# A change to a kernel

A Trainium2 kernel in raw Bass. Each change is traced through the code before it is run; then its result is given, and at the end why.

## The inputs

From the reference program:

~~~python
kernel_name = 'mk_decoder_postln_d2_seqx_r4_39d455'
~~~

The reference program's inputs, by name, type and shape:

~~~text
x: float32 [8, 256, 256]
ctx_768: float32 [8, 77, 192]
L0_attn_W_in: float32 [1024, 256]
L0_attn_conv_w: float32 [512, 4]
L0_attn_conv_b: float32 [512]
L0_attn_W_xproj: float32 [544, 512]
L0_attn_D: float32 [512]
L0_attn_W_out: float32 [256, 512]
L0_xattn_Wq: float32 [256, 1024]
L0_xattn_Wk: float32 [192, 1024]
L0_xattn_Wv: float32 [192, 1024]
L0_xattn_Wo: float32 [1024, 256]
L0_xattn_bo: float32 [256]
L0_ffn_w12: float32 [8, 512, 256]
L0_ffn_w3: float32 [8, 256, 256]
L0_ffn_shared_w1: float32 [1024, 256]
L0_ffn_shared_w2: float32 [1024, 256]
L0_ffn_shared_w3: float32 [256, 1024]
L0_ffn_router_w: float32 [8, 256]
L0_ffn_expert_bias: float32 [8]
L1_attn_w_qkv: float32 [768, 256]
L1_attn_w_out: float32 [256, 256]
L1_attn_b_out: float32 [256]
L1_xattn_Wq: float32 [256, 1024]
L1_xattn_Wk: float32 [192, 1024]
L1_xattn_Wv: float32 [192, 1024]
L1_xattn_Wo: float32 [1024, 256]
L1_xattn_bo: float32 [256]
L1_ffn_g_info: float32 [12, 2, 256]
L1_ffn_W_qkv: float32 [256, 768]
L1_ffn_W_proj: float32 [256, 256]
L1_ffn_b_proj: float32 [256]
~~~

## The kernel

This version passes the check below. Parts that the changes do not touch are left out, as marked.

~~~python
from contextlib import ExitStack
from itertools import chain
import numpy as np
import concourse.bass as bass
from concourse import mybir
F32 = mybir.dt.float32
F32R = mybir.dt.float32r
BF16 = mybir.dt.bfloat16
F16 = mybir.dt.float16
U32 = mybir.dt.uint32
LIFT = float(10 * np.log(2.0))
ALU = mybir.AluOpType
# ... lines 13 to 15 left out
P = 128
B, S, D, CK, CD = 8, 256, 256, 77, 192
H = 16
NE = 8
REG = 5
# ... lines 21 to 27 stand in the diff
LAY1F = [("wkv", 3072), ("bao", 256), ("bo", 256), ("fb", 256), ("g", 256)]
LAYR = [("rw", 16), ("rb", 8)]
LAYC = [("ident", 128), ("ones", 128), ("ropec", 32), ("ropes", 32), ("tri", 64), ("vm", 16), ("vmi", 16), ("half", 32), ("lift", 1),
        ("upper", 128), ("k256", 8), ("iota", 23)]
NS = 4
NU = NE + NS
NT = 23
# ... lines 35 to 38 left out
    at, out = 0, {}
# ... lines 40 to 43 left out
P0, N0 = places(LAY0)
# ... lines 45 to 53 left out
    def at(self, *step):
        return self.sem, self.value[step]
    def up(self, *step):
        self.n += 1
        assert self.value[step] == self.n, (step, self.n)
        return self.sem
class Stream:
    pass
# ... lines 62 to 67 left out
def cols(t, *idx):
    return tuple(v[idx] for v in t)
def mm3(pe, o, l, r, start, stop):
    pe.matmul(o, l[0], r[0], start=start, stop=False)
    pe.matmul(o, l[0], r[1], start=False, stop=False)
    return pe.matmul(o, l[1], r[0], start=False, stop=stop)
def pause(n):
    for _ in range(n):
        yield
def in_turn(first, second, steps, after):
    done, live = 0, True
    for j in range(4 * steps + 1):
        while live and done < steps * (j // steps) + after[j % steps]:
            live = next(first, first) is not first
            done += 1
        next(second, None)
    for _ in chain(first, second):
        pass
# ... lines 86 to 94 left out
def together(gens):
    for _ in beside(gens):
        pass
def program(nc, x_in, ctx_in, w0_in, w0f_in, wu_in, wr_in, w1_in, w1f_in, const_in, out, keep, xs, ys):
    es = ExitStack()
    with es:
        def sb(name, n, dt=F32, scope=es):
            return scope.enter_context(nc.sbuf_tensor(name, [P, n], dt))
        def sem(name):
            return es.enter_context(nc.semaphore(name))
# ... lines 105 to 119 left out
        streams = []
        for i in range(2):
# ... lines 122 to 124 left out
            st.ps = es.enter_context(nc.psum_tensor(f"ps{i}", [P, 2048], F32))
# ... lines 126 to 132 left out
        def bank(st, i, n=512):
            return st.ps[:, 512 * i:512 * i + n]
# ... lines 135 to 137 left out
        w0, w0_raw = weights("w0", N0, ph1)
# ... lines 139 to 146 left out
        for st in streams:
# ... lines 148 to 179 left out
        w0_lo_v = Signal(sem("w0_lo_v"), [("win",), ("wz",)])
# ... lines 181 to 185 left out
        gate_pe = Signal(sem("gate_pe"), [*[("sc", q) for q in range(4)], ("turned",), ("slots",)])
        gate_act = Signal(sem("gate_act"), [("th", q) for q in range(4)])
        gate_dve = Signal(sem("gate_dve"), [("x",), ("sc",), ("v",), *[(f"{w}{q}",) for q in range(4) for w in ("c", "t", "a", "r")], ("M",), ("four",),
# ... lines 189 to 192 left out
        pick = Signal(sem("choose"), [(k,) for k in range(12)])
        pick_pe = Signal(sem("choose_pe"), [("rows",), ("all",)])
# ... lines 195 to 239 left out
        MOE = [(n, k) for n in range(NS) for k in range(2)]
# ... lines 241 to 260 left out
        r_pe = Signal(sem("r_pe"), [("xT", 0), ("xT", 1), *routed(("h1", 0), ("h2", 0), ("xT", 2), ("dn", -1)), ("dn", NT - 1)])
        r_act = Signal(sem("r_act"), [("w", 0), ("xT", 0), ("xT", 1), ("w", 1), ("w", 2), *routed(("silu", 0), ("hi", 0), ("xT", 2), ("w", 3))])
        r_dve = Signal(sem("r_dve"), [("w", 0), ("xT", 0), ("xT", 1), ("w", 1), ("w", 2), *routed(("h", 0), ("lo", 0), ("xT", 2), ("y", -1), ("w", 3)), ("y", NT - 1)])
        r_pool = Signal(sem("r_pool"), [("w", j) for j in TILES])
        for st in streams:
            i, bs = st.i, st.batches
            st.l0_pe = Signal(sem(f"l0_pe{i}"), steps(["xT", "xb", "z", "proj", "bc", "y"], bs))
            st.l0_act = Signal(sem(f"l0_act{i}"), steps(["xT", "xb", "z", "xc", "xr", "B", "abs", "exp", "ln", "y"], bs))
            st.l0_dve = Signal(sem(f"l0_dve{i}"), steps(["z0", "xT", *CONV, "xr", "Bc", "g", "sp", "dl", "yf", "y", *LN], bs))
# ... lines 270 to 277 left out
            st.moe_act = Signal(sem(f"moe_act{i}"), [(b, "xT") for b in bs] + [(*t, s) for t in MOE for s in ("silu", "hi")])
# ... lines 279 to 367 left out
        counts, slot, picked = rt[:, 512:648], rt[:, 648:776], rt[:, 776:904]
# ... lines 369 to 390 left out
        def ln_room(st, room=None):
# ... lines 392 to 399 left out
        def last_x0(eng):
            for st in streams:
                eng.wait_ge(*st.x_dve[0].at(st.batches[-1], "ln"))
        def last_moe(eng):
            eng.wait_ge(*r_pe.at("dn", NT - 1))
            for st in streams:
                eng.wait_ge(*st.n_dve.at(st.batches[0], "ln"))
            eng.wait_ge(*w1s["lo"].at("wp"))
        def last_x1(eng):
            for st in streams:
                eng.wait_ge(*st.x_pe[1].at(st.batches[-1], "y"))
        def last_q(eng):
            for st in streams:
                eng.wait_ge(*st.q_dve.at(st.batches[-1], "sim"))
                eng.wait_ge(*st.q_act.at(st.batches[-1], "c2"))
                eng.wait_ge(*st.q_pool.at(st.batches[-1], "bias"))
# ... lines 416 to 418 left out
        def _(sp):
# ... lines 420 to 429 left out
            sp.dma_start(ctxT[:, 0:3 * B * CP], ctx_in).then_inc(d_ctx, 16)
# ... lines 431 to 453 left out
            sp.wait_ge(*gate_dve.at("idx"))
# ... lines 455 to 505 left out
            for n in range(3):
                for st in streams:
                    b = st.batches[n]
                    sp.wait_ge(*st.f_dve.at(b, "v"))
                    sp.dma_start(f_views(st, b).rawf, keep[b + 2]).then_inc(d_raw[st.i], 16)
            for n in range(4):
                for st in streams:
                    b = st.batches[n]
# ... lines 514 to 518 left out
        def _(pe):
# ... lines 520 to 538 left out
            def l0(st, b):
# ... lines 540 to 547 left out
                pe.wait_ge(*w0_lo_v.at("win"))
                for c in range(4):
                    for k in range(2):
                        m = mm3(pe, st.ps[:, 1024 + c * 256:1280 + c * 256], cols(v.win, A, k, slice(c * 128, (c + 1) * 128)), cols(xT, A, k), k == 0, k == 1)
                m.then_inc(sig.up(b, "xb"), 1)
                yield
                pe.wait_ge(*w0_lo_v.at("wz"))
                for c in range(4):
                    for k in range(2):
                        m = mm3(pe, st.ps[:, c * 256:256 + c * 256], cols(v.wz, A, k, slice(c * 128, (c + 1) * 128)), cols(xT, A, k), k == 0, k == 1)
                m.then_inc(sig.up(b, "z"), 1)
                yield
                pe.wait_ge(*st.l0_dve.at(b, "xr"))
                pe.wait_ge(*st.l0_act.at(b, "z"))
# ... lines 562 to 572 stand in the diff
                pe.matmul(st.ps[:, 0:256], ones[0:16, :], v.Bc[0:16, :], start=True, stop=True).then_inc(sig.up(b, "bc"), 1)
                yield
                if b < 2:
# ... lines 576 to 590 left out
                pe.wait_ge(*w0_lo_p.at("wout"))
                for j in range(2):
                    for k in range(4):
                        m = mm3(pe, bank(st, 3)[:, j * 256:(j + 1) * 256], cols(v.yr, A, k, slice(j * 128, (j + 1) * 128)), cols(v.wout, A, k), k == 0, k == 3)
                m.then_inc(sig.up(b, "y"), 1)
            def xattn(st, b, L):
# ... lines 597 to 599 left out
                if not L:
                    pe.wait_ge(*w0_lo_p.at("wo"))
# ... lines 602 to 615 left out
                for i in range(2):
                    if i:
                        yield
                    for c in range(4):
                        for k in range(2):
                            m = mm3(pe, pair(st, i)[:, c * 256:(c + 1) * 256], cols(v.wq, A, k, slice((4 * i + c) * 128, (4 * i + c + 1) * 128)), cols(xT, A, k), k == 0, k == 1)
# ... lines 622 to 647 left out
                for g in G4:
# ... lines 649 to 652 left out
                    elif g == 2:
# ... lines 654 to 658 left out
                    if g:
                        if g == 1:
                            pe.wait_ge(*dve_.at(b, "u3"))
                        elif g == 3:
# ... lines 663 to 669 left out
                for c in range(8):
# ... lines 671 to 673 left out
                    for j in range(2):
                        m = mm3(pe, bank(st, j)[:, 0:256], cols(v.OT, A, c, slice(j * 128, (j + 1) * 128)), cols(v.wo, A, c), c == 0, c == 7)
                m.then_inc(sig.up(b, "y"), 1)
            def x0_all(st):
                for b in st.batches:
# ... lines 679 to 684 left out
            together([x0_all(st) for st in streams])
            last_x0(pe)
            def route(st):
                for b in st.batches:
# ... lines 689 to 692 left out
            together([route(st) for st in streams])
            for st in streams:
                pe.wait_ge(*st.moe_dve.at(st.batches[-1], "xT"))
            pe.wait_ge(*rw["lo"].at("rw"))
            for q in range(4):
                for k in range(2):
                    m = mm3(pe, bank(streams[q // 2], 2 + q % 2)[0:8, :], cols(rw2, A, k), tuple(w[:, k, 512 * q:512 * (q + 1)] for w in xTall), k == 0, k == 1)
                m.then_inc(gate_pe.up("sc", q), 1)
            def turn_scores():
                pe.wait_ge(*gate_act.at("th", 3))
                for t in range(16):
# ... lines 704 to 712 stand in the diff
                    pe.matmul(og[:, :, i + 1:4, :], ones, cg[:, :, i:i + 1, :].to_broadcast([P, 4, 3 - i, 8]), start=False, stop=False)
                for g in range(3):
                    pe.matmul(o[:, 32 * g + 32:128], ones, fours[:, 8 * g:8 * g + 8].unsqueeze(1).to_broadcast([P, 12 - 4 * g, 8]), start=False, stop=g == 2)
                for g in range(4):
                    m = pe.matmul(o[:, 128:136], ones, fours[:, 8 * g:8 * g + 8], start=g == 0, stop=g == 3)
                m.then_inc(gate_pe.up("slots"), 1)
            def down(st, n, k, turn):
                pr = (turn) % 2
# ... lines 721 to 723 left out
                for t in range(4):
                    for c in range(2):
                        m = mm3(pe, pair(st, pr)[:, 256 * t:256 * (t + 1)], cols(hr, A, c, slice(128 * t, 128 * (t + 1))), cols(dn, A, c), c == 0, c == 1)
                m.then_inc(st.moe_pe.up(n, k, "dn"), 1)
            def moe(st):
# ... lines 729 to 738 stand in the diff
                    for c in range(4):
# ... lines 740 to 749 stand in the diff
                            pe.wait_ge(*st.moe_dve.at(*prev[0:2], "acc"))
                        for q in range(2):
                            m = mm3(pe, bank(st, 2 * pr + c % 2), cols(up, A, q, slice(128 * c, 128 * (c + 1))),
                                    tuple(w[:, q, 512 * half:512 * (half + 1)] for w in xTall), q == 0, q == 1)
                        if c == 1:
# ... lines 755 to 762 stand in the diff
                st = streams[j % 2]
                pe.wait_ge(d_xs[j % 3], 16 * (j // 3 + 1))
# ... lines 765 to 772 left out
            def up_of(j):
# ... lines 774 to 778 left out
                for i, h in enumerate(("h1", "h2")):
                    if j < 2 and i == 0:
                        pe.wait_ge(*st.moe_act.at(NS - 1, 1, "silu"))
                    elif j < 2:
                        pe.wait_ge(*st.moe_dve.at(NS - 1, 1, "acc"))
                    elif i == 0:
                        pe.wait_ge(*r_dve.at("lo", j - 2))
                    for c in range(2):
                        for q in range(2):
                            m = mm3(pe, bank(st, 1 + i)[:, 256 * c:256 * (c + 1)], cols(up, A, q, slice(256 * i + 128 * c, 256 * i + 128 * (c + 1))), cols(rxT[j % 2], A, q), q == 0, q == 1)
                    m.then_inc(r_pe.up(h, j), 1)
            def down_of(j):
# ... lines 791 to 796 left out
                for t in range(2):
                    for c in range(2):
                        m = mm3(pe, bank(st, 3)[:, 256 * t:256 * (t + 1)], cols(hr, A, c, slice(128 * t, 128 * (t + 1))), cols(dn, A, c), c == 0, c == 1)
# ... lines 800 to 803 left out
            for j in TILES:
                up_of(j)
                if j + 2 < NT:
# ... lines 807 to 809 left out
            down_of(NT - 1)
            last_moe(pe)
            def qkv(st, b, w, sig, dve_):
                xT = xT_of(st, 3)
                pe.wait_ge(*dve_.at(b, "xT"))
                for j in range(2):
                    for k in range(2):
                        mm3(pe, bank(st, 2 + j), cols(xT, A, k, slice(j * 128, (j + 1) * 128)), cols(w, A, k, slice(0, 512)), k == 0, k == 1)
                for j in range(2):
                    for k in range(2):
                        m = mm3(pe, bank(st, 1)[:, j * 256:(j + 1) * 256], cols(xT, A, k, slice(j * 128, (j + 1) * 128)), cols(w, A, k, slice(512, 768)), k == 0, k == 1)
# ... lines 821 to 875 left out
            def a1(st, b):
# ... lines 877 to 882 left out
                else:
                    pe.wait_ge(*r_dve.at("y", NT - 1))
# ... lines 885 to 934 left out
            tp(top[0:2, 0:128], ext).then_inc(pick_pe.up("rows"), 1)
            pe.wait_ge(*pick_max.at("wide"))
            tp(top[:, 128:130], gsq[0:2, 0:128], 2).then_inc(pick_pe.up("all"), 1)
            def fa(st, b):
# ... lines 939 to 985 left out
                next(nxt, None)
# ... lines 987 to 989 left out
                next(nxt, None)
# ... lines 991 to 1007 left out
            def fa_all(st):
                for b in st.batches:
                    yield from fa(st, b)
                    yield
            together([fa_all(st) for st in streams])
        @block.scalar
        def _(act):
            def copy(o, i):
                return act.activation(o, i, ACT.Copy)
            def turned_x(st, b, hi, pe_, sig):
                act.wait_ge(*pe_.at(b, "xT"))
                copy(hi, k2(bank(st, 0))).then_inc(sig.up(b, "xT"), 1)
            def split0(name):
                a, n = P0[name]
                act.wait_ge(d_w0[name], 16)
                copy(w0[0][:, a:a + n], w0_raw[:, a:a + n]).then_inc(w0_hi.up(name), 1)
            def l0(st, b):
# ... lines 1025 to 1028 left out
                if b == 0:
                    for name in ("win", "wz", "wxp", "wout"):
# ... lines 1031 to 1033 left out
                copy(v.xb[:, :, 3:259], c4(pair(st, 1))).then_inc(sig.up(b, "xb"), 1)
# ... lines 1035 to 1039 left out
                act.activation(v.xcf, v.xcf, ACT.Silu).then_inc(sig.up(b, "xc"), 1)
                yield
                act.wait_ge(*sig.at(b, "xc"))
# ... lines 1043 to 1049 stand in the diff
                act.wait_ge(*sig.at(b, "abs"))
                act.activation(v.tAf, v.tAf, ACT.Exp, scale=-1.0).then_inc(sig.up(b, "exp"), 1)
                yield
# ... lines 1053 to 1056 left out
                copy(v.yr[0], v.sz).then_inc(sig.up(b, "y"), 1)
                yield
                if b == 0:
                    split0("wq")
                    split0("wo")
                yield
            def xattn(st, b, L):
                v, sig, pe_, dve_ = x_views(st, L), st.x_act[L], st.x_pe[L], st.x_dve[L]
                mix_dve = st.a_dve if L else st.l0_dve
                if L:
                    for i, o in enumerate((bank(st, 0), bank(st, 2))):
                        yield
                        act.wait_ge(*pe_.at(b, f"v{i}"))
                        copy(v.V[:, 512 * i:512 * i + 512], o[0:CK, :]).then_inc(sig.up(b, f"v{i}"), 1)
                    yield
                    act.wait_ge(*st.x_pool[L].at(b, "kz"))
                    for i, o in enumerate((bank(st, 3), bank(st, 1))):
                        act.wait_ge(*pe_.at(b, f"k{i}"))
                        kc = c4(o[:, 0:4 * CW])
                        copy(v.K[0:64, 4 * i:4 * i + 4, 0:CK], kc[0:64, :, 0:CK])
                        copy(v.K[64:128, 4 * i:4 * i + 4, CK:2 * CK], kc[64:128, :, 0:CK]).then_inc(sig.up(b, f"k{i}"), 1)
# ... lines 1078 to 1081 left out
                for i in range(2):
                    yield
                    act.wait_ge(*pe_.at(b, f"q{i}"))
                    copy(v.QT[:, 4 * i:4 * i + 4], c4(pair(st, i))).then_inc(sig.up(b, f"q{i}"), 1)
# ... lines 1086 to 1092 left out
                for g in range(5):
                    yield
                    if g < 4:
# ... lines 1096 to 1098 left out
                        copy(v.PT[g % 2], st.ps[0:CK, 0:1024]).then_inc(sig.up(b, f"t{g}"), 1)
                    yield
                    if g:
                        act.wait_ge(*pe_.at(b, f"o{g - 1}"))
                        copy(v.OT[0][:, 2 * g - 2:2 * g], k2(bank(st, 2 + (g - 1) % 2))).then_inc(sig.up(b, f"o{g - 1}"), 1)
                    yield
            def x0_all(st):
                for b in st.batches:
# ... lines 1107 to 1114 left out
            copy(rwr[0][:, :], part(wr, PR, "rw")).then_inc(rw["hi"].up("rw"), 1)
            def split_unit(n):
# ... lines 1117 to 1121 left out
                copy(uw[i][0][:, :], raw[:, UW * i:UW * (i + 1)]).then_inc(unit["hi"].up(n), 1)
# ... lines 1123 to 1132 left out
            def split_of(j):
# ... lines 1134 to 1143 left out
                copy(ruw[j % 4][0], rraw[r]).then_inc(r_act.up("w", j), 1)
            def turned_tokens(j):
# ... lines 1146 to 1148 left out
                copy(rxT[j % 2][0], k2(bank(streams[j % 2], 0))).then_inc(r_act.up("xT", j), 1)
            def moe(st):
                hf = st.m[2][:, 0:1024]
                for turn, (n, k) in enumerate(MOE):
# ... lines 1153 to 1156 left out
                    if turn:
                        act.wait_ge(*st.moe_dve.at(*MOE[turn - 1], "h"))
                    else:
                        act.wait_ge(*gate_pe.at("turned"))
                    act.activation(hf, pair(st, a), ACT.Silu).then_inc(st.moe_act.up(n, k, "silu"), 1)
# ... lines 1162 to 1164 left out
                    if turn:
                        act.wait_ge(*st.moe_pe.at(*MOE[turn - 1], "dn"))
                    copy(st.r[2][:, 0:1024], pair(st, 1 - a)).then_inc(st.moe_act.up(n, k, "hi"), 1)
# ... lines 1168 to 1171 left out
            def weights1():
# ... lines 1173 to 1175 left out
                for n, a in enumerate(range(0, N1, 960)):
                    copy(w1[0][:, a:a + 960], w1_raw[:, a:a + 960]).then_inc(w1s["hi"].up(a), 1)
# ... lines 1178 to 1180 left out
                copy(wp[0][:, :], wp_raw[:, :]).then_inc(w1s["hi"].up("wp"), 1)
# ... lines 1182 to 1186 left out
            for j in TILES:
# ... lines 1188 to 1193 left out
                act.activation(rhf[s], bank(streams[s], 1), ACT.Silu).then_inc(r_act.up("silu", j), 1)
# ... lines 1195 to 1199 left out
                copy(rh[s][0], bank(streams[s], 2)).then_inc(r_act.up("hi", j), 1)
# ... lines 1201 to 1206 left out
            def attend(st, b, v, sig, pe_):
                for c in range(4):
                    yield
                    act.wait_ge(*pe_.at(b, f"s{c}"))
                    act.activation(v.P, st.ps[:, :], ACT.Exp, scale=0.25).then_inc(sig.up(b, f"e{c}"), 1)
            def turned_heads(st, b, o, i, sig, pe_, step):
                act.wait_ge(*pe_.at(b, "t" + step[1:]))
                copy(o.rearrange("p c n -> p (c n)"), pair(st, i)).then_inc(sig.up(b, step), 1)
            def project_out(st, b, v, sig, pe_):
                act.wait_ge(*pe_.at(b, "oT"))
                copy(v.oT[0], k2(bank(st, 2))).then_inc(sig.up(b, "oT"), 1)
            def a1(st, b):
# ... lines 1219 to 1223 left out
                copy(v.va[:, :, :, 0:16], bank(st, 1).rearrange("p (k h n) -> p k h n", k=2, h=16)).then_inc(sig.up(b, "va"), 1)
# ... lines 1225 to 1236 left out
            def fq(st, b):
# ... lines 1238 to 1243 left out
                for j in range(2):
                    copy(qkv[:, j, 0:512], bank(st, 2 + j)).then_inc(sig.up(b, f"c{j}"), 1)
                copy(qkv[:, :, 512:768], k2(bank(st, 1))).then_inc(sig.up(b, "c2"), 1)
# ... lines 1247 to 1257 left out
            def fa(st, b):
# ... lines 1259 to 1264 left out
                act.activation(v.px, st.ps[:, :].rearrange("p (a n) -> p a n", a=4)[:, :, 0:64], ACT.Exp, scale=0.25).then_inc(sig.up(b, "ex"), 1)
                yield
                act.wait_ge(*pe_.at(b, "xo"))
                copy(v.ox_[:, :, 0:8], bank(st, 0)[:, 0:32].rearrange("p (c n) -> p c n", c=4)).then_inc(sig.up(b, "xo"), 1)
# ... lines 1269 to 1280 left out
            def early(st, b):
# ... lines 1282 to 1284 left out
                copy(v.qT[:, 0:2, :], bank(st, 3).rearrange("p (c n) -> p c n", c=2)).then_inc(sig.up(b, "Tqa"), 1)
# ... lines 1286 to 1289 left out
                copy(v.qT[:, 2:4, :], bank(st, 1).rearrange("p (c n) -> p c n", c=2)).then_inc(sig.up(b, "Tq"), 1)
                act.wait_ge(*pe_.at(b, "xt"))
                copy(v.qx[:, :, 0:8], bank(st, 0)[:, 0:128].rearrange("p (c n) -> p c n", c=4)[:, :, 0:8]).then_inc(sig.up(b, "xe"), 1)
# ... lines 1293 to 1296 left out
            together([fa_all(st) for st in streams])
        @block.vector
        def _(dve):
            def tt(o, a, b_, op):
                return dve.tensor_tensor(o, a, b_, op)
# ... lines 1302 to 1312 left out
            def layernorm(st, b, sig, pool_, ps=None, room=None):
                xb = xb_of(b)
                s6, mv, rs = ln_room(st, room)
                if ps is not None:
                    tt(xb, ps, xb, ALU.add).then_inc(sig.up(b, "add"), 1)
# ... lines 1318 to 1331 left out
            def l0(st, b):
# ... lines 1333 to 1336 left out
                if b == 0:
                    for name in ("win", "wz"):
                        p0, n0 = P0[name]
                        dve.wait_ge(*w0_hi.at(name))
                        tt(w0[1][:, p0:p0 + n0], w0_raw[:, p0:p0 + n0], w0[0][:, p0:p0 + n0].bitcast(F32), ALU.subtract).then_inc(w0_lo_v.up(name), 1)
# ... lines 1342 to 1353 left out
                yield
                dve.wait_ge(*act_.at(b, "xr"))
# ... lines 1356 to 1362 stand in the diff
                xv, xsig, xpe = x_views(st, 0), st.x_dve[0], st.x_pe[0]
                def values(i):
# ... lines 1365 to 1381 left out
                tt(v.tA, v.tA, st.ps[:, 0:256].unsqueeze(1).to_broadcast([P, 4, 256]), ALU.mult).then_inc(sig.up(b, "dl"), 1)
# ... lines 1383 to 1441 left out
            together([x0_all(st) for st in streams])
# ... lines 1443 to 1446 left out
            def route(st):
                for b in st.batches:
                    turned_x(st, b, cols(xTall, A, A, slice(256 * b, 256 * (b + 1))), st.moe_act, st.moe_dve)
                    yield
            together([route(st) for st in streams])
# ... lines 1452 to 1461 left out
            def norm_only(st, b):
                if b >= 2:
                    routed_add(st, b)
                yield from layernorm(st, b, st.n_dve, st.n_pool, room=n_room(st))
                yield
            for t in range(8):
                r = dve.tensor_copy(xc[:, 512 * t:512 * (t + 1)], xres[:, 512 * t:512 * (t + 1)])
            r.then_inc(gate_dve.up("x"), 1)
# ... lines 1470 to 1473 left out
            ts(score, bank(streams[1], 3)[:, 0:128], 0.5, 0.5, ALU.mult, ALU.add).then_inc(gate_dve.up("sc"), 1)
            dve.wait_ge(*gate_dve.at("sc"))
            tt(te(biased), te(score), rb.unsqueeze(1).to_broadcast([P, 16, 8]), ALU.add).then_inc(gate_dve.up("v"), 1)
            dve.wait_ge(*gate_dve.at("v"))
            c1, c2 = (c.rearrange("p (t e f) -> p t e f", t=4, e=8) for c in (cmp1, cmp2))
            def gates(qs):
                for q in qs:
                    v = te(biased)[:, 4 * q:4 * q + 4, :]
                    mine, other = v.unsqueeze(3).to_broadcast([P, 4, 8, 8]), v.unsqueeze(2).to_broadcast([P, 4, 8, 8])
                    if q:
                        dve.wait_ge(*gate_dve.at(f"r{q - 1}"))
                    tt(c2, other, mine, ALU.is_equal).then_inc(gate_dve.up(f"c{q}"), 1)
                    tt(c1, other, mine, ALU.is_gt)
                    dve.wait_ge(*gate_dve.at(f"c{q}"))
                    tt(c2, c2, tri.unsqueeze(1).to_broadcast([P, 4, 8, 8]), ALU.mult).then_inc(gate_dve.up(f"t{q}"), 1)
                    dve.wait_ge(*gate_dve.at(f"t{q}"))
                    tt(cmp1, cmp1, cmp2, ALU.add).then_inc(gate_dve.up(f"a{q}"), 1)
                    dve.wait_ge(*gate_dve.at(f"a{q}"))
                    reduce(rank[:, 32 * q:32 * q + 32], cmp1.rearrange("p (a f) -> p a f", f=8), ALU.add).then_inc(gate_dve.up(f"r{q}"), 1)
            def choose():
                dve.wait_ge(*gate_dve.at("r3"))
                ts(chosen, rank, 2.0, None, ALU.is_lt).then_inc(gate_dve.up("M"), 1)
                dve.wait_ge(*gate_dve.at("M"))
                reduce(fours.rearrange("p (g e) -> p g e", g=4), chosen.rearrange("p (g i e) -> p g e i", g=4, i=4), ALU.add).then_inc(gate_dve.up("four"), 1)
# ... lines 1498 to 1504 stand in the diff
                dve.wait_ge(*sig.at("gt"))
                reduce(ntiles, te(over), ALU.add).then_inc(sig.up("nt"), 1)
# ... lines 1507 to 1519 left out
                ts(ends[:, 8:16], ends[:, 8:16], ends[:, 7:8], None, ALU.add)
                ts(base, ahead[:, 0:8], 256.0, -1.0, ALU.mult, ALU.add).then_inc(sig.up("e2"), 1)
# ... lines 1522 to 1527 stand in the diff
                dve.wait_ge(*sig.at("slot"))
                stt(te(late), te(counts[:, 0:128]), 512.0, step.unsqueeze(1).to_broadcast([P, 16, 8]), ALU.is_gt, ALU.mult)
# ... lines 1530 to 1547 left out
            def down(st, turn):
                n, k = MOE[turn]
                half, pr = st.i + 2 * k, turn % 2
                dve.wait_ge(*st.moe_pe.at(n, k, "dn"))
                if turn > 1:
                    dve.wait_ge(*st.moe_dve.at(*MOE[turn - 2], "acc"))
# ... lines 1554 to 1561 left out
                dve.wait_ge(*r_act.at("xT", j))
                tt(rxT[j % 2][1], k2(bank(streams[j % 2], 0)), rxT[j % 2][0].bitcast(F32), ALU.subtract).then_inc(r_dve.up("xT", j), 1)
# ... lines 1564 to 1573 stand in the diff
                    tt(pair(st, b_), hf, pair(st, b_), ALU.mult).then_inc(st.moe_dve.up(n, k, "h"), 1)
                    if turn == 7 and st.i == 1:
                        turned_tokens(0)
                    dve.wait_ge(*st.moe_act.at(n, k, "hi"))
                    tt(st.r[2][:, 1024:2048], pair(st, b_), st.r[2][:, 0:1024].bitcast(F32), ALU.subtract).then_inc(st.moe_dve.up(n, k, "lo"), 1)
# ... lines 1579 to 1594 stand in the diff
                    dve.wait_ge(d_ys[j % 2], 16 * (j // 2))
                dve.tensor_copy(ry[j % 2], bank(streams[j % 2], 3)).then_inc(r_dve.up("y", j), 1)
            for j in TILES:
                s = j % 2
                dve.wait_ge(*r_pe.at("h2", j))
                dve.wait_ge(*r_act.at("silu", j))
# ... lines 1601 to 1603 left out
                if j + 2 < NT:
                    turned_tokens(j + 2)
                if j:
                    outputs_of(j - 1)
                if j + 3 < NT:
# ... lines 1609 to 1617 stand in the diff
            gvec = part(w1f, P1F, "g")
            tt(gsq, gvec, gvec, ALU.mult).then_inc(gsum.up("sq"), 1)
            dve.wait_ge(*gsum.at("sq"))
            reduce(gg, gsq.rearrange("p (h n) -> p h n", h=16), ALU.add).then_inc(gsum.up("gg"), 1)
            def maxima_of(st, b, v, sig, pe_):
                dve.wait_ge(*st.nm_pool.at("zero"))
                for c in range(4):
                    dve.wait_ge(*pe_.at(b, f"mx{c}"))
                    reduce(v.NM[:, :, :, 16 + c].rearrange("p j a -> p a j"), st.ps[:, :].rearrange("p (a j n) -> p a j n", a=4, j=2),
# ... lines 1627 to 1741 left out
            for st in streams:
                first = front(st, st.i)
# ... lines 1744 to 1760 left out
            dve.wait_ge(*pick_pe.at("rows"))
# ... lines 1762 to 1785 left out
            def fa(st, b):
# ... lines 1787 to 1792 left out
                reduce(v.nx[:, :, 16], st.ps[:, :].rearrange("p (a n) -> p a n", a=4)[:, :, 0:256], ALU.max, negate=True).then_inc(sig.up(b, "nx0"), 1)
# ... lines 1794 to 1810 left out
                dve.reciprocal(v.rx, src[:, :, 16]).then_inc(sig.up(b, "xr"), 1)
                dve.wait_ge(*sig.at(b, "xr"))
# ... lines 1813 to 1830 left out
        def _(pool):
            def split0(name):
                a, n = P0[name]
                pool.wait_ge(*w0_hi.at(name))
                pool.tensor_tensor(w0[1][:, a:a + n], w0_raw[:, a:a + n], w0[0][:, a:a + n].bitcast(F32), ALU.subtract).then_inc(w0_lo_p.up(name), 1)
# ... lines 1836 to 1876 left out
            def x0_all(st):
                for b in st.batches:
# ... lines 1879 to 1883 left out
            pool.memset(ctxT[:, 3 * B * CP:], 0.0).then_inc(ctx_pad.up("pad"), 1)
            pool.wait_ge(d_cst, 16)
            for name in ("wxp", "wout"):
# ... lines 1887 to 1889 left out
            together([x0_all(st) for st in streams])
# ... lines 1891 to 1911 left out
            pool.wait_ge(*gate_dve.at("idx"))
# ... lines 1913 to 1930 left out
            for j in range(1, NT):
                split_of(j)
                if j == NT - 4:
# ... lines 1934 to 1945 stand in the diff
            pool.wait_ge(d_w1f, 16)
            for st in streams:
                pool.memset(st.sm[:, 128:384], 0.0).then_inc(st.nm_pool.up("zero"), 1)
            def a1(st, b):
# ... lines 1950 to 1953 left out
                if b + 2 < B:
# ... lines 1955 to 1959 left out
                yield from norm_only(st, b + 2) if b + 2 < B else pause(4)
# ... lines 1961 to 1989 left out
            def fq(st, b):
# ... lines 1991 to 1993 left out
                yield from blank(st, b + 2) if b + 2 < B else pause(1)
# ... lines 1995 to 1998 left out
                if b == B - 1:
# ... lines 2000 to 2004 left out
            def second(st):
                for b in st.batches:
# ... lines 2007 to 2012 left out
            together([second(st) for st in streams])
            for n in range(4):
                for st in streams:
                    for _ in layernorm(st, st.batches[n], st.f_dve, st.f_pool):
                        pass
def consts():
    c = np.zeros((P, NC_), np.float32)
# ... lines 2020 to 2022 left out
    put("ident", np.eye(P, dtype=np.float32))
    put("ones", 1.0)
    inv = (1.0 / np.float32(10000.0) ** (np.arange(0, 16, 2, dtype=np.float32) / np.float32(16))).astype(np.float32)
    ang = np.arange(S, dtype=np.float32)[:, None] * inv[None, :]
    cos, sin = np.cos(ang).astype(np.float32), np.sin(ang).astype(np.float32)
    put("ropec", np.concatenate([cos, cos], 1).reshape(2, P, 16).transpose(1, 0, 2).reshape(P, 32))
    put("ropes", np.concatenate([-sin, sin], 1).reshape(2, P, 16).transpose(1, 0, 2).reshape(P, 32))
    put("tri", np.tril(np.ones((8, 8), np.float32), -1).reshape(1, 64))
    valid = np.ones((P, 16), np.float32)
# ... lines 2032 to 2036 left out
    put("upper", np.triu(np.ones((P, P), np.float32)))
    put("k256", 256.0 * np.arange(8, dtype=np.float32))
    put("iota", np.arange(23, dtype=np.float32))
    return c
def kernel(**inputs):
    import concourse.bacc as _bacc
    from concourse.bass_utils import run_bass_kernel_spmd as _run
    a = {k: np.asarray(v) for k, v in inputs.items()}
    def rows(w):
        k, n = w.shape
        return w.reshape(k // P, P, n).transpose(1, 0, 2).reshape(P, -1)
    def all_rows(v):
# ... lines 2049 to 2056 stand in the diff
    w3 = a["L0_ffn_w3"].transpose(0, 2, 1).reshape(NE, 2, P, 256)
    s1 = a["L0_ffn_shared_w1"].T.reshape(2, P, 4, 256)
    s2 = a["L0_ffn_shared_w2"].T.reshape(2, P, 4, 256)
    s12 = np.concatenate([s1, s2], 3).transpose(2, 0, 1, 3)
    s3 = a["L0_ffn_shared_w3"].T.reshape(4, 2, P, 256)
    up = np.concatenate([w12, s12], 0).transpose(2, 0, 1, 3).reshape(P, NU, 1024)
    dn = np.concatenate([w3, s3], 0).transpose(2, 0, 1, 3).reshape(P, NU, 512)
    wu = np.concatenate([up, dn], 2).reshape(P, -1)
    wr = np.concatenate([rows(a["L0_ffn_router_w"].T), all_rows(a["L0_ffn_expert_bias"])], 1)
    w1 = np.concatenate([rows(a["L1_attn_w_qkv"].T), rows(a["L1_attn_w_out"].T), rows(a["L1_xattn_Wq"]), rows(a["L1_xattn_Wo"]),
                         rows(a["L1_ffn_W_qkv"]), rows(a["L1_ffn_W_proj"])], 1)
    w1f = np.concatenate([kv(a["L1_xattn_Wk"], a["L1_xattn_Wv"]), all_rows(a["L1_attn_b_out"]), all_rows(a["L1_xattn_bo"]),
                          all_rows(a["L1_ffn_b_proj"]), all_rows(a["L1_ffn_g_info"][0, 0])], 1)
    cT = a["ctx_768"]
    cT = np.concatenate([cT, cT[:, CK - 1:CK]], 1).reshape(B * CP, CD).T
    none = np.zeros_like(cT[P:CD])
    ctx = np.concatenate([cT[0:P], np.concatenate([cT[P:CD], none], 0), np.concatenate([none, cT[P:CD]], 0)], 1)
    x = a["x"].reshape(16, P, D).transpose(1, 0, 2).reshape(P, -1)
    arrays = {"x_dram": x, "ctx_dram": ctx, "w0_dram": w0, "w0f_dram": w0f, "wu_dram": wu, "wr_dram": wr, "w1_dram": w1,
              "w1f_dram": w1f, "const_dram": consts()}
    arrays = {k: np.ascontiguousarray(v) for k, v in arrays.items()}
    nc = _bacc.Bacc("TRN2", target_bir_lowering=False, num_devices=1)
    args = [nc.dram_tensor(k, v.shape, F32, kind="ExternalInput").ap() for k, v in arrays.items()]
    args.append(nc.dram_tensor("out_dram", (B * S, D), F32, kind="ExternalOutput").ap())
    args.append(nc.dram_tensor("keep_dram", (B, P, 1536), F32, kind="Internal").ap())
    args += [nc.dram_tensor(k, (256 * NT, D), F32, kind="Internal").ap() for k in ("xs_dram", "ys_dram")]
    program(nc, *args)
    r = _run(nc, [arrays], core_ids=[0])
    return r.results[0]["out_dram"].reshape(B, S, D)
~~~

## The check

Each version is built for the chip and then run in the instruction-level simulator with its race detector on. The run must end, and the outputs must be finite and agree with the reference within bounds. A version can fail by a data race, a semaphore race, a deadlock, NaN or inf, wrong values, a read of memory that it has not written, or a refusal by the build. The simulator fills memory that was never written with NaN and refuses most reads of bytes that still belong to an earlier tile. The race detector takes semaphore waits and drains, with what follows from them, as order. Queue order serves between TensorE's matmuls and transposes, except in the row-tile case below; on another engine it does not order a compute instruction's write after an earlier compute instruction's read, whatever the distance. It also counts as data races, when nothing orders them, two engines on one PSUM bank and 32-partition quadrant, reads included; two matmuls from different row tiles of one tiling mode into one bank and quadrant; and two Pool instructions in which different Q7 cores both read or both write the same 16 partitions, the cores being counted from each operand's start partition. A wait on an engine's compute instruction covers its earlier compute instructions. Most reads of SBUF or PSUM bytes last written under another tensor's name are refused, padding included.

## Change 1, to the kernel above

~~~diff
--- before.py
+++ after.py
@@ -21,7 +21,7 @@
 BIG = float(2.0 ** 100)
 EPS = 1e-5
 A = slice(None)
-LAY0 = [("win", 1024), ("wz", 1024), ("wxp", 2176), ("wout", 1024), ("wq", 2048), ("wo", 2048)]
+LAY0 = [("win", 1024), ("wz", 1024), ("wxp", 2240), ("wout", 1024), ("wq", 2048), ("wo", 2048)]
 LAY0F = [("conv", 24), ("bo", 256), ("wkv", 3072)]
 LAY1 = [("wqkv", 1536), ("wao", 512), ("wq", 2048), ("wo", 2048), ("fqkv", 1536)]
 NP = 512
@@ -562,11 +562,10 @@
                 pe.wait_ge(*w0_lo_p.at("wxp"))
                 for c in range(4):
                     for k in range(4):
-                        mm3(pe, st.ps[:, 1024 + c * 256:1280 + c * 256], cols(v.wxp, A, k, slice(32 + c * 128, 160 + c * 128)), cols(v.xr, A, k), k == 0, k == 3)
-                yield
-                for c in range(2):
-                    for k in range(4):
-                        m = mm3(pe, st.ps[:, c * 256:(c + 1) * 256], cols(v.wxp, A, k, slice(16 * c, 16 * c + 128)), cols(v.xr, A, k), k == 0, k == 3)
+                        mm3(pe, st.ps[:, 1024 + c * 256:1280 + c * 256], cols(v.wxp, A, k, slice(48 + c * 128, 176 + c * 128)), cols(v.xr, A, k), k == 0, k == 3)
+                yield
+                for k in range(4):
+                    m = mm3(pe, st.ps[0:48, 0:256], cols(v.wxp, A, k, slice(0, 48)), cols(v.xr, A, k), k == 0, k == 3)
                 m.then_inc(sig.up(b, "proj"), 1)
                 yield
                 pe.wait_ge(*st.l0_dve.at(b, "Bc"))
@@ -704,9 +703,10 @@
                     m = tp(bank(streams[1], 3)[:, 8 * t:8 * t + 8], streams[t // 8].m[2][0:8, 128 * (t % 8):128 * (t % 8 + 1)], 8)
                 m.then_inc(gate_pe.up("turned"), 1)
             def slots_of():
-                o = bank(streams[1], 3)
+                o = bank(streams[0], 1)
                 og = o[:, 0:128].rearrange("p (g i e) -> p g i e", g=4, i=4)
                 cg = chosen.rearrange("p (g i e) -> p g i e", g=4, i=4)
+                pe.wait_ge(*streams[0].moe_act.at(*MOE[0], "silu"))
                 pe.wait_ge(*gate_dve.at("four"))
                 pe.matmul(o[:, 0:128], upper, chosen, start=True, stop=False)
                 for i in range(3):
@@ -729,10 +729,10 @@
                 prev = None
                 for turn, (n, k) in enumerate(MOE):
                     half = st.i + 2 * k
+                    if turn == 1 and st.i == 0:
+                        pe.wait_ge(*gate_dve.at("cp"))
                     if prev is not None:
                         down(st, *prev)
-                    if turn == 1 and st.i == 1:
-                        slots_of()
                     a, b_ = turn % 2, 1 - turn % 2
                     up = tuple(k2(w[:, 0:1024]) for w in uw[n % 2])
                     pe.wait_ge(*unit["lo"].at(n))
@@ -740,10 +740,10 @@
                         pr = a if c < 2 else b_
                         if c == 0 and turn:
                             pe.wait_ge(*st.moe_dve.at(*MOE[turn - 1], "lo"))
-                        elif c == 1 and turn == 1 and st.i == 1:
-                            pe.wait_ge(*gate_dve.at("cp"))
                         elif c >= 2 and turn == 0:
                             pe.wait_ge(*gate_act.at("th", 2 * st.i + c % 2))
+                            if c == 2 and st.i == 0:
+                                turn_scores()
                             if c == 3 and st.i == 1:
                                 pe.wait_ge(*gate_dve.at("sc"))
                         elif c == 2:
@@ -755,8 +755,8 @@
                             m.then_inc(st.moe_pe.up(n, k, "h1"), 1)
                     m.then_inc(st.moe_pe.up(n, k, "h2"), 1)
                     prev = (n, k, a)
-                    if turn == 0 and st.i == 0:
-                        turn_scores()
+                    if turn == 0 and st.i == 1:
+                        slots_of()
                     yield
             together([moe(st) for st in streams])
             def turn_tokens(j):
@@ -1043,7 +1043,7 @@
                 copy(v.xr[0], v.xc).then_inc(sig.up(b, "xr"), 1)
                 yield
                 act.wait_ge(*pe_.at(b, "proj"))
-                copy(v.Bc[0:16, :], st.ps[0:16, 0:256]).then_inc(sig.up(b, "B"), 1)
+                copy(v.Bc[0:16, :], st.ps[32:48, 0:256]).then_inc(sig.up(b, "B"), 1)
                 yield
                 act.activation(v.tAf, pair(st, 1), ACT.Abs).then_inc(sig.up(b, "abs"), 1)
                 yield
@@ -1356,7 +1356,7 @@
                 tt(v.xr[1], v.xc, v.xr[0].bitcast(F32), ALU.subtract).then_inc(sig.up(b, "xr"), 1)
                 yield
                 dve.wait_ge(*act_.at(b, "B"))
-                tt(v.Bc[0:16, :], v.Bc[0:16, :], st.ps[0:16, 256:512], ALU.mult).then_inc(sig.up(b, "Bc"), 1)
+                tt(v.Bc[0:16, :], v.Bc[0:16, :], st.ps[0:16, 0:256], ALU.mult).then_inc(sig.up(b, "Bc"), 1)
                 yield
                 dve.wait_ge(*act_.at(b, "z"))
                 tt(v.szf, v.szf, v.xcf, ALU.mult).then_inc(sig.up(b, "g"), 1)
@@ -1498,7 +1498,8 @@
             def slots():
                 sig = gate_dve
                 dve.wait_ge(*gate_pe.at("slots"))
-                dve.tensor_copy(counts, bank(streams[1], 3)[:, 0:136]).then_inc(sig.up("cp"), 1)
+                dve.tensor_copy(counts, bank(streams[0], 1)[:, 0:136]).then_inc(sig.up("cp"), 1)
+                yield
                 dve.wait_ge(*sig.at("cp"))
                 over, parts = picked[:, 0:64], picked
                 tt(te(over), counts[:, 128:136].unsqueeze(2).to_broadcast([P, 8, 8]), k256.unsqueeze(1).to_broadcast([P, 8, 8]), ALU.is_gt).then_inc(sig.up("gt"), 1)
@@ -1522,6 +1523,7 @@
                 dve.wait_ge(*sig.at("e2"))
                 tt(step, ahead[:, 8:16], ahead[:, 0:8], ALU.subtract)
                 tt(passed.rearrange("p (t e) -> p t e", e=16), ends.unsqueeze(1).to_broadcast([P, NT, 16]), iota.unsqueeze(2).to_broadcast([P, NT, 16]), ALU.is_le).then_inc(sig.up("bs"), 1)
+                yield
                 dve.wait_ge(*sig.at("bs"))
                 ts(step, step, 256.0, -512.0, ALU.mult, ALU.add)
                 tt(te(slot), te(counts[:, 0:128]), base.unsqueeze(1).to_broadcast([P, 16, 8]), ALU.add).then_inc(sig.up("slot"), 1)
@@ -1564,10 +1566,10 @@
             def moe(st):
                 hf = st.m[2][:, 0:1024]
                 for turn, (n, k) in enumerate(MOE):
-                    if turn == 1 and st.i == 1:
-                        slots()
                     if turn:
                         down(st, turn - 1)
+                    if turn == 1:
+                        next(finding, None)
                     b_ = 1 - turn % 2
                     dve.wait_ge(*st.moe_pe.at(n, k, "h2"))
                     dve.wait_ge(*st.moe_act.at(n, k, "silu"))
@@ -1579,16 +1581,18 @@
                     if turn == 6 and st.i == 1:
                         split_of(0)
                     if turn == 0 and st.i == 0:
-                        gates((2, 3))
-                        choose()
-                    yield
-            gates((0, 1))
+                        next(finding)
+                    yield
+            gates(range(4))
+            choose()
+            finding = slots()
             together([moe(st) for st in streams])
             down(streams[0], len(MOE) - 1)
             turned_tokens(1)
             split_of(1)
             down(streams[1], len(MOE) - 1)
             split_of(2)
+            firsts = [norm_only(st, st.batches[0]) for st in streams]
             def outputs_of(j):
                 dve.wait_ge(*r_pe.at("dn", j))
                 if j > 1:
@@ -1609,9 +1613,15 @@
                     split_of(j + 3)
                 if j == NT - 3:
                     routed_add(streams[0], 0)
+                    next(firsts[0])
                 elif j == NT - 2:
+                    next(firsts[0])
+                    next(firsts[0])
                     routed_add(streams[1], 1)
-            together([norm_only(st, st.batches[0]) for st in streams])
+                    next(firsts[1])
+            for first in firsts:
+                for _ in first:
+                    pass
             outputs_of(NT - 1)
             last_moe(dve)
             dve.wait_ge(d_w1f, 16)
@@ -1934,12 +1944,14 @@
                     for i in range(2):
                         pool.wait_ge(d_ys[i], 16 * 8)
                     gather(streams[0], 0)
-                elif j == NT - 3:
+                elif j == NT - 2:
                     gather(streams[1], 1)
             def norm_only(st, b):
                 yield from layernorm(st, b, st.n_dve, st.n_pool, n_room(st))
                 yield
-            together([norm_only(st, st.batches[0]) for st in streams])
+            for st in streams:
+                for _ in norm_only(st, st.batches[0]):
+                    pass
             last_moe(pool)
             for i in range(2):
                 pool.wait_ge(d_ys[i], 16 * ((NT + 1 - i) // 2))
@@ -2049,8 +2061,10 @@
         return np.broadcast_to(v.reshape(1, -1), (P, v.size))
     def kv(wk, wv):
         return np.concatenate([wk[0:P], wv[0:P], np.concatenate([wk[P:CD], wv[P:CD]], 0)], 1)
+    wxp = a["L0_attn_W_xproj"].T
+    wxp = np.concatenate([wxp[:, 0:16], np.zeros((512, 16), np.float32), wxp[:, 16:]], 1)
     conv = np.concatenate([a["L0_attn_conv_w"], a["L0_attn_conv_b"][:, None], a["L0_attn_D"][:, None]], 1)
-    w0 = np.concatenate([rows(a["L0_attn_W_in"][:512].T), rows(a["L0_attn_W_in"][512:].T), rows(a["L0_attn_W_xproj"].T), rows(a["L0_attn_W_out"].T),
+    w0 = np.concatenate([rows(a["L0_attn_W_in"][:512].T), rows(a["L0_attn_W_in"][512:].T), rows(wxp), rows(a["L0_attn_W_out"].T),
                          rows(a["L0_xattn_Wq"]), rows(a["L0_xattn_Wo"])], 1)
     w0f = np.concatenate([rows(conv), all_rows(a["L0_xattn_bo"]), kv(a["L0_xattn_Wk"], a["L0_xattn_Wv"])], 1)
     w12 = a["L0_ffn_w12"].transpose(0, 2, 1).reshape(NE, 2, P, 512)
~~~

### Trace

1. The hunks, in diff order:
   - LAY0: "wxp" grows from 2176 to 2240 columns, so N0 and the w0 tiles grow by 64 columns.
   - PE l0: the 512 delta columns are now read from 48 on. The two M=128 projections become one M=48 projection into `st.ps[0:48, 0:256]`.
   - PE slots_of: output moves from bank 3 of stream 1 to bank 1 of stream 0, with a new wait on stream 0's first "silu".
   - PE moe: "cp" wait moved to stream 0 turn 1. `turn_scores()` now sits inside stream 0 turn 0 at c == 2, and `slots_of()` follows stream 1 turn 0.
   - ACT l0: "B" is read from partitions 32:48. DVE l0: the other factor is read from 0:16, columns 0:256.
   - DVE slots(): becomes a generator with two yields, reading the new bank.
   - DVE moe: gates and choose run before the loop, and `finding` is stepped in turns 0 and 1.
   - DVE tail: the first norms start inside the TILES loop.
   - Pool: `gather(streams[1], 1)` moves from j = 20 to j = 21, and the norms run stream by stream.
   - Host: 16 zero columns are inserted into W_xproj.T.

2. Do the wxp columns agree? The old row was 2176/4 = 544 columns: 16, 16, 512. The new row is 560: first group 0:16, zeros 16:32, second group 32:48, delta 48:560. The delta slices are 48:176 up to 432:560 for c = 3, ending exactly at 560. The single projection puts the first group on partitions 0:16 and the second on 32:48. Before, "B" copied the first and DVE multiplied by the second; now the factors are swapped. The product commutes, so `v.Bc` holds the same values. Partitions 16:32 hold zeros and no printed line reads them.

3. Are these operands legal and ordered? The output starts at partition 0 with M = 48, K = 128, N = 256, within a bank. ACT reads PSUM at partition 32, a quadrant start, and writes SBUF partition 0. DVE reads PSUM and SBUF at partition 0. PE waits `st.l0_act.at(b, "z")` before overwriting bank 0. ACT waits "proj", DVE waits "B", and PE waits "Bc" before the "bc" matmul overwrites columns 0:256. ACT's read is thus finished before DVE's, and DVE's before PE's write. The chain closes.

4. Space and loading of wxp: growth is 64 × 4 = 256 bytes per copy, raw, hi and lo, at most 768 bytes per partition in the ph1 scope. The total cannot be formed. `split0` takes offset and length from P0, so every column is written under w0's name. The line that forms `v.wxp` is left out. The DRAM side follows `v.shape`.

5. Does `turn_scores()` in mid-turn clash? Stream 0 turn 0 writes banks 0 and 1 for c = 0, 1 and increments "h1". At c = 2 it waits th 0, then th 3 inside turn_scores, and transposes into bank 3 of stream 1. That bank held score q = 3, which th 3 has consumed. Nothing on ACT's printed path to th depends on the moe matmuls. ACT's first silu writes `st.m[2]`, the transposes' source, only after gate_pe "turned". Stream 1's c = 3, which overwrites that bank, waits `gate_dve.at("sc")`, DVE's read of it. The increments remain sc 0–3, turned, slots, matching the Signal list.

6. Is bank 1 of stream 0 free for slots_of? Turn 0 has a = 0, so c = 1 wrote bank 1 and ACT's silu reads `pair(st, 0)`, banks 0 and 1. `pe.wait_ge(*streams[0].moe_act.at(*MOE[0], "silu"))` orders that read before the matmuls. ACT's "hi" and DVE's "h" and "lo" use pair 1, banks 2 and 3. DVE's copy waits "slots". The next PE writer of bank 1 is `down(st, *prev)` in stream 0 turn 1 with pr = 0, preceded by `pe.wait_ge(*gate_dve.at("cp"))`. No two engines meet in that bank.

7. Was the removed "cp" wait at c == 1 of stream 1 still needed? In turn 1, c = 1 writes bank 3 of stream 1, which slots no longer uses. Its earlier readers, silu and "lo" of turn 0, are covered by the wait on "lo" at c == 0. Removal is sound, and c >= 2 in later turns still reaches the "acc" branch.

8. Can the new order deadlock? DVE: gates, choose ("four"), stream 0 turn 0 through "lo", then `next(finding)` waiting for "slots". PE: stream 0 turn 0, stream 1 turn 0, then slots_of, which needs silu and "four". Stream 1 turn 0 needs th 2, th 3 and "sc", all produced before DVE's moe, and needs no DVE "h" of stream 1. Then "cp" lets PE enter stream 0 turn 1. The order is acyclic on printed lines.

9. Is the generator stepped to its end? Step 1 in stream 0 turn 0 yields after "cp". Step 2 in stream 0 turn 1 runs gt to bs. Step 3 in stream 1 turn 1 runs the rest to the end, with `next(finding, None)` absorbing exhaustion. gate_dve increments stay c0 … r3, M, four, cp, gt …, the former order, so the assert in `up` holds. Each half starts with its own wait, "cp" and "bs". Now "idx" follows `down(st1, 0)`, whose matmuls need unit 0, already needed by turn 0.

10. Does starting the norms early read unfinished data? At j = 20 DVE runs `routed_add(streams[0], 0)` and at once the first norm stage. The same-engine read after write here needs a wait or an explicit drain; the Trainium skill's VectorE page says that the per-op DRAIN does not make it safe. Is one there? The DVE `norm_only` already has `routed_add(st, b)` directly followed by `layernorm` for b >= 2, with the same arguments, so this adjacency occurs in code that passes the detector; the inner wait itself is on left-out lines. At j = 21 two more stages of batch 0, then routed_add and one stage of batch 1.

11. Can three `next` calls exhaust `firsts[0]`? Pool's norm_only is paired with `pause(4)`, suggesting three yields in layernorm plus one. DVE's count is on left-out lines; two plus the final yield suffices.

12. Can the tail deadlock? Pool at j = 19 gathers batch 0; at 21, after split_of(21), batch 1; after split_of(22), the norm of stream 0, then stream 1. DVE waits for Pool's norm of batch 0. Four `ruw` slots mean Pool's split 22 needs tile 18's matmuls, and ACT's and DVE's "w" for j + 3 are issued at their tile 19. None needs DVE to pass j = 21. Pool's stream 1 norm waits for DVE's stage, which comes after stream 0's stages. Both engines agree in order.

13. Are the gathered rows complete? The wait `16 * 8` on both d_ys covers tiles 0–15 and was passed at j = 19; moving batch 1's gather later only adds time. DVE's ry reuse wait keeps a ninth store from filling the eighth's count. The early norm's scratch, `n_room(st)`, is on left-out lines: whether it shares bytes with tiles 20–22 cannot be settled. Its n_dve and n_pool signals are per stream, so their order is unchanged.

14. Weighing: no printed line shows a fault. The riskiest new access is slots_of in bank 1 of stream 0, closed by the silu wait before it and the "cp" wait ahead of `down`. The residual risk is a race through the unseen norm scratch, then the small SBUF growth. The forecast is that the version passes.

Verdict before the run: it passes the check (chance of passing: 80 in 100).

### Result

The version passed the check.

## Why change 1 passed

A near version deadlocked:

~~~text
DeadlockException: Deadlock detected!
simulate(): machine quiescent with 14 timeline(s) still parked — deadlock:
  Core 0: DVE waits for PL, PL waits for DVE.
  Core 0: DVE is stuck at I-14198 (TensorScalarPtr, kernel.py:1305): n_pool0 (Sem172) is 1 and must be >= 2. PL I-16284 (TensorTensor, kernel.py:1858) would add 1, but comes 1 instruction after I-16282, where PL is stuck; 6 more instructions would add to it.
  Core 0: PL is stuck at I-16282 (TensorScalarPtr, kernel.py:1855): n_dve1 (Sem201) is 4 and must be >= 5. DVE I-14203 (BNStatsAggregate, kernel.py:1325) would a
~~~

From that version to this one:

~~~diff
--- before.py
+++ after.py
@@ -1950,5 +1950,7 @@
                 yield from layernorm(st, b, st.n_dve, st.n_pool, n_room(st))
                 yield
-            together([norm_only(st, st.batches[0]) for st in streams])
+            for st in streams:
+                for _ in norm_only(st, st.batches[0]):
+                    pass
             last_moe(pool)
             for i in range(2):
~~~

The place most open to breaking is the tail, where DVE's first norms now start inside the TILES loop while Pool works its half of the same norms. DVE takes stream 0 first: one stage at `j == NT - 3`, two more at `j == NT - 2`, and only then `routed_add(streams[1], 1)` and `next(firsts[1])`. Both queues are served in program order, so Pool must not ask for stream 1 before it has given stream 0 what DVE waits for.

The line that keeps this is Pool's `for st in streams:` over `norm_only(st, st.batches[0])`, which finishes stream 0 before touching stream 1.

The near version kept `together([norm_only(...)])` on Pool. Its message shows the cycle. DVE is stuck with n_pool0 at 1, needing 2; the increment is I-16284, behind I-16282, where Pool is stuck. I-16282 needs n_dve1 at 5 and finds 4; the message places that increment at DVE's I-14203, after the stuck I-14198. Pool had alternated into stream 1 while DVE still needed its next stream 0 step.

The rule is the code's: two in-order queues that wait on each other must take the streams in a compatible order. The message confirms it. The passing kernel before the change ran `together` on both engines, so the orders matched there.

On a chip. No chip run of this version is shown, and a pass in the simulator leaves that open.

The trace in hindsight. The forecast was right. Step 12 decided it: Pool's stream 1 norm waits for DVE's stage, "which comes after stream 0's stages", and both engines agree in order. The near run confirms that this order is what matters, though step 14 named the `slots_of` bank as the riskiest access and the norm scratch as the residual risk, not this order.

Step 7 is wrong in two details, though its conclusion holds. In turn 0 `silu` reads `pair(st, 0)`, banks 0 and 1, so the earlier readers of bank 3 are ACT's "hi" and DVE's "h" and "lo"; the wait on "lo" covers them, since DVE waits for "hi" before it. The "acc" branch is `elif c == 2:`, so c == 3 does not reach it and is covered by the wait at c == 2.

Steps 10, 11 and 13 rested on left-out lines: the wait at the end of `routed_add`, the number of `layernorm`'s yields, and the bytes of `n_room(st)`. Step 4 could form no space total. The pass settles these doubts for the simulator: no race was reported, and the build found room.

To carry over. When one engine's interleaved generators are unrolled to run one stream ahead of another, check that the partner engine's order over the streams changes with it, by walking both in-order queues through their mutual waits.
